# A change to a kernel

A Trainium2 kernel in raw Bass. Each change is traced through the code before it is run; then its result is given, and at the end why.

## The inputs

The reference program's inputs, by name, type and shape:

~~~text
x: float32 [1354, 512]
adj: float32 [1354, 1354]
L0_gnn_W1: float32 [512, 64]
L0_gnn_W2: float32 [64, 64]
L0_gnn_W3: float32 [512, 64]
L0_gnn_U1_0: float32 [512, 512]
L0_gnn_U1_1: float32 [512, 512]
L0_gnn_U2_0: float32 [512, 512]
L0_gnn_U2_1: float32 [512, 512]
L0_gnn_gamma: float32 [512]
L0_gnn_beta: float32 [512]
~~~

## The kernel

This version passes the check below. Parts that the changes do not touch are left out, as marked.

~~~python
from contextlib import ExitStack
import concourse.bass as bass
from concourse import mybir
F32 = mybir.dt.float32
F32R = mybir.dt.float32r
BF16 = mybir.dt.bfloat16
I32 = mybir.dt.int32
U32 = mybir.dt.uint32
ALU = mybir.AluOpType
ACT = mybir.ActivationFunctionType
AX = mybir.AxisListType
RMAX = bass.bass_isa.ReduceOp.max
P = 128
TOP_P = 0.9
LN_EPS = 1e-5
LAYER_EPS = 1e-5
HALVINGS = (3, 4)
ACT_TILES = 4
AHEAD = 2
AIMS = ((3.0, 3.0), (5.0, 4.0, 3.0))
ROUNDS = (1, 2)
MORE_ROUNDS = 2
CLIP = 0.03
def gnn_kernel(nc, x, adj, w1, w2, w3, u1_0, u1_1, u2_0, u2_1, gamma, beta, out):
    N, D = x.shape
    NT = -(-N // P)
    KB = D // P
    DA = w2.shape[0]
    LAST = N - (NT - 1) * P
    FULL = (NT - 1) * P
    NW = NT * P
    HALF = KB * D
    ALL_ROUNDS = -(-N // 8)
    FLOOR = (1 - TOP_P) * 0.999 / N
    CEILING = 1.001
    BT = 512 // P
    NB = -(-NT // BT)
    def batch(b):
        return range(b * BT, min((b + 1) * BT, NT))
    def rows(i):
        return P if i < NT - 1 else LAST
    def span(i):
        return slice(i * P, i * P + rows(i))
    chunks = [(a, min(a + 512, N)) for a in range(0, N, 512)]
    ctx = ExitStack()
    with ctx:
        def sb(name, shape, dt=F32):
            return ctx.enter_context(nc.sbuf_tensor(name, shape, dt))
        def sem(name):
            return ctx.enter_context(nc.semaphore(name))
        def dram(name, shape, dt):
            return nc.dram_tensor(name, shape, dt, kind="Internal").ap()
        panels_d = dram("panels_d", (NT, P, 2 * NW), F32)
        ht_d = dram("ht_d", (NT, P, 2 * D), F32)
        xat_d = dram("xat_d", (NT, P, 2 * D), F32)
        g_d = dram("g_d", (N, 2, D), F32)
        h_d = dram("h_d", (N, D), F32)
        part_d = dram("part_d", (N, D), F32)
        part2_d = dram("part2_d", (N, D), F32)
        x1_d = dram("x1_d", (N, D), F32)
        E = sb("E", [P, NT * N])
        XA = sb("XA", [P, 2 * NT * D], F32R)
        XB = sb("XB", [P, 2 * NT * D], F32R)
        PAN = sb("PAN", [P, 4 * HALF], F32R)
        AR = sb("AR", [P, 2 * N])
        X = sb("X", [P, 2 * (N + 8)])
        Q = sb("Q", [P, N], F32R)
        TR = sb("TR", [P, 2 * 2 * D], F32R)
        STG = sb("STG", [P, 4 * D])
        ident_r = sb("ident_r", [P, P], F32R)
        ident2_r = sb("ident2_r", [P, P], F32R)
        ident = ident_r[:, :].bitcast(F32)
        state = sb("state", [P, 13 * NT])
        mask = sb("mask", [P, 2 * NT], U32)
        cand = sb("cand", [P, 8])
        take = sb("take", [P, 8])
        cum = sb("cum", [P, 9])
        flag = sb("flag", [P, 2])
        small = sb("small", [P, 16])
        pairs = sb("pairs", [P, 16])
        variances, root_pair, scale_pair, shift_pair, means, temp_pair = (
            pairs[:, 2 * k:2 * k + 2] for k in range(6))
        y_mean_var, x1_mean_var = pairs[:, 12:14], pairs[:, 14:16]
        mean_vars = pairs[:, 12:16].rearrange("p (a c) -> p a c", c=2)
        act_scratch = small[:, 15:16]
        y_bn, x1_bn = small[:, 2:8], small[:, 8:14]
        turn = sb("turn", [P, 32], BF16)
        turned_flags = sb("turned_flags", [P, 32], BF16)
        S, T, lo, hi, m_lo, m_hi, t_try, m_try, nmax, rD, rowsum, colsum, rR = (
            state[:, k * NT:(k + 1) * NT] for k in range(13))
        lo_var, ln_rstd, ln_shift, up_f = nmax, m_hi, t_try, rD
        mean_var = state[:, 2 * NT:4 * NT]
        half_dinv = t_try
        positive = lo
        dinv = m_try
        minus_try, sign_sum = colsum, nmax
        up, down = mask[:, 0:NT], mask[:, NT:2 * NT]
        def Et(i):
# ... lines 99 to 163 left out
        g_loaded = sem("g_loaded")
        panel_loaded = [sem(f"panel_loaded{k}") for k in range(2)]
        part_loaded = [sem(f"part_loaded{k}") for k in range(2)]
        xin_loaded = [sem(f"xin_loaded{k}") for k in range(2)]
        gb_loaded = sem("gb_loaded")
        row2_loaded = [sem(f"row2_loaded{k}") for k in range(2)]
        x1_loaded = [sem(f"x1_loaded{k}") for k in range(2)]
        ht_stored = [sem(f"ht_stored{k}") for k in range(2)]
        tr_stored = [sem(f"tr_stored{k}") for k in range(2)]
        h_stored = sem("h_stored")
        panel_stored = [sem(f"panel_stored{k}") for k in range(2)]
        g_stored = sem("g_stored")
        part_stored = [sem(f"part_stored{k}") for k in range(2)]
        part2_stored = [sem(f"part2_stored{k}") for k in range(2)]
        x1_stored = [sem(f"x1_stored{k}") for k in range(2)]
        out_stored = [sem(f"out_stored{k}") for k in range(2)]
        ident_zeroed = sem("ident_zeroed")
        ident_made = sem("ident_made")
        idents_r_made = sem("idents_r_made")
        zeroed = sem("zeroed")
        big_zeroed = sem("big_zeroed")
        ln_var = sem("ln_var")
        ln_root = sem("ln_root")
        ln_scale = sem("ln_scale")
        h_made = sem("h_made")
        h_high = sem("h_high")
        h_low = sem("h_low")
        w1t_turned = sem("w1t_turned")
        w1t_copied = sem("w1t_copied")
        w12_made = sem("w12_made")
        wqk_high = sem("wqk_high")
        wqk_low = sem("wqk_low")
        u1_high = sem("u1_high")
        u1_low = sem("u1_low")
        u2_high = sem("u2_high")
        u2_low = sem("u2_low")
        turned = sem("turned")
        t_high = sem("t_high")
        t_low = sem("t_low")
        qk_made = sem("qk_made")
        qk_high = sem("qk_high")
        qk_low = sem("qk_low")
        logits_made = sem("logits_made")
        max_made = sem("max_made")
        exp_made = sem("exp_made")
        row_summed = sem("row_summed")
        rR_made = sem("rR_made")
        panel_turned = sem("panel_turned")
        panel_high = sem("panel_high")
        panel_low = sem("panel_low")
        product_made = sem("product_made")
        product_read = sem("product_read")
        g_made = sem("g_made")
        g_high = sem("g_high")
        g_low = sem("g_low")
        weights_made = sem("weights_made")
        flags_made = sem("flags_made")
        flags_joined = sem("flags_joined")
        v_made = sem("v_made")
        v_high = sem("v_high")
        v_low = sem("v_low")
        part_made = sem("part_made")
        rg_made = sem("rg_made")
        part2_made = sem("part2_made")
        dinv_root_in = sem("dinv_root_in")
        dinv_root = sem("dinv_root")
        var_made = sem("var_made")
        root_made = sem("root_made")
        scales_made = sem("scales_made")
        y_normed = sem("y_normed")
        x1_made = sem("x1_made")
        w_normed = sem("w_normed")
        w_high = sem("w_high")
        w_low = sem("w_low")
        both_summed = sem("both_summed")
        y1_made = sem("y1_made")
        y1_high = sem("y1_high")
        y1_low = sem("y1_low")
        last_made = sem("last_made")
        out_made = sem("out_made")
        act_own = sem("act_own")
        dve_own = sem("dve_own")
        pool_own = sem("pool_own")
        taken = sem("taken")
        try_made = sem("try_made")
        act_scratched = sem("act_scratched")
        act_evaluated = sem("act_evaluated")
        def uses(i):
            return i // 2 + 1
        def total(slot):
            return (NT - slot + 1) // 2
        def tr_stores(n):
            return sum(1 for m in range(n % 2, n + 1, 2) if m >= 2 * NT)
        def qk_count(i):
            return NB + i + 1
        def bank(n):
            return n % 2 if n < NT else 1
        def tile_used(eng, n):
            if n < 2 * NT:
                eng.wait_ge(g_made, n - NT + 1)
# ... lines 264 to 270 stand in the diff
            for i in range(NT):
                sp.dma_start(xh(i), x[span(i), :]).then_inc(x_loaded[i], 16)
                if i == 1:
                    sp.dma_start(stg(0)[:, 0:KB * DA].rearrange("p (k a) -> p k a", k=KB),
                                 w1.rearrange("(k p) a -> p k a", p=P)).then_inc(w_loaded, 16)
                    sp.dma_start(stg(1)[:, 0:KB * DA].rearrange("p (k a) -> p k a", k=KB),
                                 w3.rearrange("(k p) a -> p k a", p=P)).then_inc(w_loaded, 16)
                    sp.dma_start(stg(2)[0:DA, 0:DA], w2).then_inc(w_loaded, 16)
            for j, u in enumerate((u1_0, u1_1)):
                sp.dma_start(u1_raw(j).rearrange("p (k d) -> p k d", k=KB),
                             u.rearrange("(k p) d -> p k d", p=P)).then_inc(u_loaded, 16)
            for i in range(2):
                sp.dma_start(ar(i), adj[span(i), :]).then_inc(adj_loaded[i], 16)
            for i in range(NT):
                sp.wait_ge(h_made, i + 1)
                sp.dma_start(h_d[span(i), :], xh(i)).then_inc(h_stored, 16)
                sp.wait_ge(t_high, i + 1)
                sp.wait_ge(t_low, i + 1)
                for half in range(2):
                    sp.dma_start(ht_d[i, :, half * D:(half + 1) * D].rearrange("p (k c) -> p k c", k=KB),
                                 ht(i, half).bitcast(F32)).then_inc(ht_stored[i // BT % 2], 16)
            def store_g(i):
                sp.wait_ge(g_high, i + 1)
                sp.wait_ge(g_low, i + 1)
                o = KO + 4 * D
                sp.dma_start(g_d[span(i)], XB[0:rows(i), o:o + 2 * D].bitcast(F32).rearrange("p (a d) -> p a d", a=2)
                             ).then_inc(g_stored, 16)
            def load_ht(i):
                if i >= 2:
                    sp.wait_ge(g_made, i - 1)
                sp.dma_start(htl(i % 2).bitcast(F32), ht_d[i]).then_inc(ht_loaded[i % 2], 16)
            sp.wait_ge(logits_made, NT)
            sp.wait_ge(ht_stored[0], 32 * len([i for i in range(NT) if i // BT % 2 == 0]))
            sp.wait_ge(ht_stored[1], 32 * len([i for i in range(NT) if i // BT % 2 == 1]))
            load_ht(0)
            load_ht(1)
            for i in range(NT):
                if i + 2 < NT:
                    sp.wait_ge(panel_turned, i + 1)
                    sp.wait_ge(row_summed, i + 1)
                    sp.dma_start(ar(i + 2), adj[span(i + 2), :]).then_inc(adj_loaded[i % 2], 16)
                sp.wait_ge(panel_high, i + 1)
                sp.wait_ge(panel_low, i + 1)
                sp.dma_start(panels_d[i], PAN[:, (i % 2) * 2 * NW:(i % 2 + 1) * 2 * NW].bitcast(F32)).then_inc(panel_stored[i % 2], 16)
                if i >= 2:
                    store_g(i - 2)
                    if i < NT:
                        load_ht(i)
            store_g(NT - 2)
            store_g(NT - 1)
            sp.wait_ge(panel_turned, NT)
            sp.wait_ge(row_summed, NT)
            sp.dma_start(AR[:, 0:HALF].rearrange("p (k d) -> p k d", k=KB),
                         u2_0.rearrange("(k p) d -> p k d", p=P)).then_inc(u2_loaded, 16)
            for i in range(NT):
                n = 2 * NT + i
                sp.wait_ge(t_high, n + 1)
                sp.wait_ge(t_low, n + 1)
                sp.dma_start(xat_d[i], TR[:, (n % 2) * 2 * D:(n % 2 + 1) * 2 * D].bitcast(F32)).then_inc(tr_stored[n % 2], 16)
            def load_xat(i):
                n = 2 * NT + i
                if i < 2:
                    tile_used(sp, 3 * NT - 1)
                    sp.wait_ge(tr_stored[(3 * NT - 2) % 2], 16 * tr_stores(3 * NT - 2))
                    sp.wait_ge(tr_stored[(3 * NT - 1) % 2], 16 * tr_stores(3 * NT - 1))
                    sp.wait_ge(h_stored, 16 * NT)
                else:
                    sp.wait_ge(v_made, i - 1)
                sp.dma_start(TR[:, (i % 2) * 2 * D:(i % 2 + 1) * 2 * D].bitcast(F32), xat_d[i]).then_inc(xat_loaded[i % 2], 16)
            def load_h(i):
                if i >= 2:
                    sp.wait_ge(part_stored[i % 2], 16 * uses(i - 2))
                sp.dma_start(stg(i % 2, i), h_d[span(i), :]).then_inc(h_loaded[i % 2], 16)
# ... lines 344 to 498 left out
        def _(act):
# ... lines 500 to 593 left out
                    act.wait_ge(panel_stored[p % 2], 16 * uses(p - 2))
                if p == 2 * NT:
                    act.wait_ge(rg_made, NT)
                nc.scalar.copy(pan(p % 2, 0), BIG[p % 2][:, 0:NW]).then_inc(panel_high, 1)
            def g_high_part(i):
                act.wait_ge(g_made, i + 1)
                if i >= 1:
                    act.wait_ge(g_stored, 16 * i)
                nc.scalar.copy(gst(0, i), ACC[1][0:rows(i), :]).then_inc(g_high, 1)
            def product_out(p, scale):
                i = p % NT
                act.wait_ge(product_made, p + 1)
                if p >= 2:
                    act.wait_ge(turned, NT + p - 1)
                nc.scalar.activation(stg(2 + p % 2, i), ACC[0][0:rows(i), :], ACT.Copy,
                                     scale=scale[0:rows(i), i:i + 1]).then_inc(product_read, 1)
            row_sum(0)
            panel_high_part(0)
            for i in range(NT):
                if i + 1 < NT:
                    row_sum(i + 1)
                    panel_high_part(i + 1)
                if i >= 1:
                    t_high_part(NT + i - 1)
                act.wait_ge(rR_made, i + 1)
                product_out(i, rR)
                if i >= 1:
                    g_high_part(i - 1)
            t_high_part(2 * NT - 1)
            panel_high_part(NT)
            g_high_part(NT - 1)
            for i in range(NT):
                if i + 1 < NT:
                    panel_high_part(NT + i + 1)
                if i >= 1:
                    t_high_part(2 * NT + i - 1)
                act.wait_ge(weights_made, i + 1)
                product_out(NT + i, rD)
                if i >= 1:
                    qk_high_part(i - 1)
            t_high_part(3 * NT - 1)
            qk_high_part(NT - 1)
            def u2_high_part(j):
                act.wait_ge(u2_loaded, 16 * (j + 1))
                if j == 0:
                    act.wait_ge(product_made, 2 * NT)
                    act.wait_ge(qk_made, qk_count(NT - 1))
                nc.scalar.copy(u2(j, 0), AR[:, 0:HALF]).then_inc(u2_high, 1)
            u2_high_part(0)
            for i in range(NT):
                exps(1, i)
                if i == 6:
                    u2_high_part(1)
            def v_high_part(i):
                act.wait_ge(v_made, i + 1)
                nc.scalar.copy(nat(XB, 0, i), BIG[i % 2][0:rows(i), D:2 * D]).then_inc(v_high, 1)
            def act_evaluate(i):
                R = rows(i)
                for f, out_ in ((ACT.Relu, m_try), (ACT.Sign, sign_sum)):
                    scratched[0] += 1
                    if scratched[0] > 2:
                        act.wait_ge(act_scratched, scratched[0] - 2)
                    o = (scratched[0] % 2) * N
                    last = nc.scalar.activation(X[0:R, N + 8:2 * N + 8].bitcast(BF16)[:, o:o + N], Et(i), f,
                                                bias=minus_try[0:R, i:i + 1], accum_out=out_[0:R, i:i + 1])
                    last.then_inc(act_scratched, 1)
            scratched = [0]
            share = NT - ACT_TILES
            for r in range(HALVINGS[1] + len(AIMS[1])):
                act.wait_ge(try_made, r + 1)
                v_due = [i for i in range(NT) if r * share <= v_after[i] < (r + 1) * share]
                for k in range(ACT_TILES):
# ... lines 666 to 671 stand in the diff
            nc.scalar.activation(colsum, rowsum, ACT.Sqrt).then_inc(dinv_root, 1)
            def roots(t):
                act.wait_ge(var_made, t)
                nc.scalar.activation(root_pair, variances, ACT.Sqrt).then_inc(root_made, 1)
            def y_norm(i):
                act.wait_ge(scales_made, i + 1)
                R = rows(i)
                nc.scalar.activation(stg(i % 2, i), stg(i % 2, i), ACT.Identity, bias=shift_pair[0:R, 0:1],
                                     scale=scale_pair[0:R, 0:1]).then_inc(y_normed, 1)
            def wst(i):
                o = (2 + i % 2) * D
                return AR[0:rows(i), o:o + D]
            def w_parts(i):
                act.wait_ge(scales_made, i + 2)
                if i >= 2:
                    act.wait_ge(w_low, i - 1)
                R = rows(i)
                nc.scalar.activation(wst(i), stg(2 + i % 2, i), ACT.Relu, bias=shift_pair[0:R, 1:2],
                                     scale=scale_pair[0:R, 1:2]).then_inc(w_normed, 1)
                act.wait_ge(w_normed, i + 1)
                act.wait_ge(rg_made, NT)
                nc.scalar.copy(nat(XA, 0, i), wst(i)).then_inc(w_high, 1)
            def sum_high_part(p):
                i = p - 3 * NT
                act.wait_ge(both_summed, i + 1)
                act.wait_ge(product_made, p - 1)
                nc.scalar.copy(pan(p % 2, 0), col2(i)).then_inc(panel_high, 1)
            panel_high_part(2 * NT)
            for i in range(NT + 3):
                if 0 <= i - 2 < NT:
                    y_norm(i - 2)
                if 0 <= i - 3 < NT:
                    w_parts(i - 3)
                if i + 1 < NT:
                    panel_high_part(2 * NT + i + 1)
                if i > NT:
                    sum_high_part(2 * NT - 1 + i)
                if 1 <= i <= NT + 1:
                    roots(i)
            def y1_part(i):
                act.wait_ge(product_made, 3 * NT + i + 1)
                if i >= 2:
                    act.wait_ge(y1_low, i - 1)
                else:
                    act.wait_ge(x1_stored[i % 2], 16 * total(i % 2))
                    act.wait_ge(x1_stored[1 - i % 2], 16 * total(1 - i % 2))
                R = rows(i)
                nc.scalar.activation(stg(2 + i % 2, i), ACC[(3 * NT + i) % 2][0:R, :], ACT.Copy,
                                     scale=half_dinv[0:R, i:i + 1]).then_inc(product_read, 1)
                act.wait_ge(product_read, 3 * NT + i + 1)
                nc.scalar.copy(nat(XB, 0, i), stg(2 + i % 2, i)).then_inc(y1_high, 1)
            for i in range(NT):
                if 2 <= i + 1 < NT:
                    sum_high_part(3 * NT + i + 1)
                y1_part(i)
        @block.vector
        def _(dve):
            own = [0]
            def link(ins):
                own[0] += 1
                ins.then_inc(dve_own, 1)
                dve.wait_ge(dve_own, own[0])
            nc.vector.memset(state[:, :], 1.0)
            nc.vector.memset(mask[:, :], 0)
            nc.vector.memset(small[:, :], 1.0)
            nc.vector.memset(pairs[:, :], 1.0)
            nc.vector.memset(flag[:, :], 0.0)
            nc.vector.memset(cum[:, :], 0.0)
            for k in range(2):
                nc.vector.memset(X[:, k * (N + 8) + N:(k + 1) * (N + 8)], 0.0)
            nc.vector.memset(ACC[0][:, :], 0.0)
            nc.vector.memset(ACC[1][:, :], 0.0).then_inc(zeroed, 1)
# ... lines 744 to 845 left out
            def rg1_step(i):
                if 0 <= i - 2 < NT:
                    g_low_part(i - 2)
                if 0 <= i + 1 < NT:
                    row_scale(i + 1)
                    column_sum(i + 1)
                    panel_low_part(i + 1)
                if 0 <= i - 1 < NT:
                    t_low_part(NT + i - 1)
# ... lines 855 to 897 left out
            def interpolate(aim):
# ... lines 899 to 904 left out
                link(nc.vector.tensor_scalar(t_try, t_try, CLIP, 1 - CLIP, ALU.max, ALU.min))
                link(nc.vector.tensor_tensor(t_try, t_try, m_try, ALU.mult))
                link(nc.vector.tensor_tensor(t_try, t_try, hi, ALU.add))
            def search(s, between):
# ... lines 909 to 915 left out
                for r in range(HALVINGS[s] + len(AIMS[s])):
                    if r < HALVINGS[s]:
                        halve()
                    else:
                        interpolate(AIMS[s][r - HALVINGS[s]])
                    if s:
                        nc.vector.tensor_scalar(minus_try, t_try, -1.0, None, ALU.mult).then_inc(try_made, 1)
                    for i in range(NT - ACT_TILES * s):
                        evaluate(i)
                        between(n)
                        n += 1
                    if s:
                        dve.wait_ge(act_evaluated, r + 1)
                        a = slice(NT - ACT_TILES, NT)
                        link(nc.vector.scalar_tensor_tensor(out=sign_sum[:, a], in0=sign_sum[:, a], scalar=float(N),
                                                            in1=t_try[:, a], op0=ALU.add, op1=ALU.mult))
                        link(nc.vector.scalar_tensor_tensor(out=m_try[:, a], in0=sign_sum[:, a], scalar=0.5,
                                                            in1=m_try[:, a], op0=ALU.mult, op1=ALU.add))
                    narrow()
            def round_of_eight(i, sync):
                R = rows(i)
                sync(nc.vector.max(cand[0:R, :], xs(i)))
                sync(nc.vector.tensor_tensor_scan(cum[0:R, 1:9], cand[0:R, :], cand[0:R, :], cum[0:R, 0:1],
                                                  ALU.add, ALU.max))
                sync(nc.vector.scalar_tensor_tensor(out=take[0:R, :], in0=cum[0:R, 0:8], scalar=T[0:R, i:i + 1],
                                                    in1=cand[0:R, :], op0=ALU.is_lt, op1=ALU.mult,
                                                    accum_out=small[0:R, 0:1]))
                nc.vector.tensor_copy(cum[0:R, 0:1], cum[0:R, 8:9])
                nc.vector.tensor_tensor(rD[0:R, i:i + 1], rD[0:R, i:i + 1], small[0:R, 0:1], ALU.add)
                sync(nc.vector.match_replace(xs(i, pad=True), take[0:R, :], xs(i, pad=True), 0.0))
            def choose(s, i):
                R = rows(i)
                if i >= 2:
                    dve.wait_ge(weights_made, NT * s + i - 1)
                if i == 1 and s == 0:
                    dve.wait_ge(row_summed, NT)
                if i == NT - 1:
                    nc.vector.memset(flag[:, 0:1], 0.0)
                link(nc.vector.scalar_tensor_tensor(out=xs(i), in0=Et(i), scalar=hi[0:R, i:i + 1], in1=Et(i),
                                                    op0=ALU.is_le, op1=ALU.mult, accum_out=small[0:R, 0:1]))
                nc.vector.tensor_tensor(cum[0:R, 0:1], S[0:R, i:i + 1], small[0:R, 0:1], ALU.subtract)
                link(nc.vector.tensor_tensor(rD[0:R, i:i + 1], S[0:R, i:i + 1], small[0:R, 0:1], ALU.subtract))
                for _ in range(ROUNDS[s]):
                    round_of_eight(i, link)
                nc.vector.tensor_tensor(flag[0:R, 0:1], cum[0:R, 0:1], T[0:R, i:i + 1],
                                        ALU.is_lt).then_inc(flags_made, 1)
            def drained(ins):
                dve.drain()
            def weigh(s, i):
                R = rows(i)
                dve.wait_ge(flags_joined, NT * s + i + 1)
                short = dve.value_load(flag[0:1, 1:2].bitcast(I32), min_val=0, max_val=2 ** 30)
                with dve.If(short > 0):
                    with dve.Fori(0, MORE_ROUNDS):
                        round_of_eight(i, drained)
                    nc.vector.memset(turn[:, :], 0.0)
                    dve.drain()
                    nc.vector.tensor_tensor(turn[0:R, 0:1], cum[0:R, 0:1], T[0:R, i:i + 1], ALU.is_lt)
                    dve.drain()
                    nc.vector.transpose(turned_flags[:, :], turn[:, :])
                    dve.drain()
                    nc.vector.tensor_reduce(small[:, 1:2], turned_flags[:, :], AX.X, ALU.max)
                    dve.drain()
                    counts = [dve.value_load(small[q:q + 1, 1:2].bitcast(I32), min_val=0, max_val=2 ** 30)
                              for q in range(0, P, 32)]
                    for q in range(4):
                        with dve.If(counts[q] > 0):
                            with dve.Fori(0, ALL_ROUNDS):
                                round_of_eight(i, drained)
                            dve.drain()
                        dve.drain()
                if s == 0:
                    link(nc.vector.reciprocal(rD[0:R, i:i + 1], rD[0:R, i:i + 1]))
                    nc.vector.tensor_tensor(Et(i), Et(i), xs(i), ALU.subtract).then_inc(weights_made, 1)
                else:
                    nc.vector.reciprocal(rD[0:R, i:i + 1], rD[0:R, i:i + 1]).then_inc(taken, 1)
            row_scale(0)
# ... lines 993 to 1017 stand in the diff
                    panel_low_part(NT + i + 1)
            qk_low_part(NT - 2)
            t_low_part(3 * NT - 1)
            qk_low_part(NT - 1)
            for i in range(NT):
                row_max(1, i)
                if i in (1, 7):
                    u2_low_part(i // 7)
            evals = (NT - ACT_TILES) * (HALVINGS[1] + len(AIMS[1]))
            rg2_after = [v_after[-1] + 8 + 5 * i for i in range(NT)]
            def between1(n):
                if n in v_after:
                    v_step(v_after.index(n))
                if n in rg2_after:
                    rg2_step(rg2_after.index(n))
            search(1, between1)
            left = [i for i in range(NT) if rg2_after[i] >= evals]
            def rest(n):
                for _ in range(min(n, len(left))):
                    rg2_step(left.pop(0))
            rest(1)
            for j in range(AHEAD + 2):
                choose(1, j)
                rest(1 + j % 2)
                if j < AHEAD + 1:
                    weigh(1, j)
            rest(NT)
            link(nc.vector.tensor_scalar(positive, rowsum, 0.0, None, ALU.is_gt))
            link(nc.vector.tensor_scalar(rowsum, rowsum, 1e-30, None, ALU.max))
            nc.vector.tensor_copy(nmax, rowsum).then_inc(dinv_root_in, 1)
            dve.wait_ge(dinv_root, 1)
            inverse_root(dinv, rowsum, colsum, nmax)
            link(nc.vector.tensor_tensor(dinv, dinv, positive, ALU.mult))
            link(nc.vector.tensor_scalar(half_dinv, dinv, 0.5, None, ALU.mult))
            def statistics(t):
                i = t - 2
                if 0 <= i < NT:
                    R = rows(i)
                    dve.wait_ge(x1_made, i + 1)
                    link(nc.vector.bn_stats(x1_bn[0:R, :], stg(2 + i % 2, i)))
                i = t - 1
                if 0 <= i < NT:
                    R = rows(i)
                    dve.wait_ge(product_made, 2 * NT + i + 1)
                    dve.wait_ge(part_loaded[i % 2], 16 * (total(i % 2) + uses(i)))
                    dve.wait_ge(taken, i + 1)
                    nc.vector.scalar_tensor_tensor(out=stg(i % 2, i), in0=ACC[i % 2][0:R, :], scalar=rD[0:R, i:i + 1],
                                                   in1=stg(i % 2, i), op0=ALU.mult, op1=ALU.add).then_inc(product_read, 1)
                    dve.wait_ge(product_read, 2 * NT + i + 1)
                    link(nc.vector.bn_stats(y_bn[0:R, :], stg(i % 2, i)))
                    nc.vector.bn_aggr(y_mean_var[0:R, :], y_bn[0:R, :])
                i = t - 2
                if 0 <= i < NT:
                    R = rows(i)
                    nc.vector.bn_aggr(x1_mean_var[0:R, :], x1_bn[0:R, :])
                dve.drain()
                nc.vector.tensor_copy(means, mean_vars[:, :, 0])
                nc.vector.tensor_scalar(variances, mean_vars[:, :, 1], LN_EPS, None, ALU.add).then_inc(var_made, 1)
            def scales(t):
                dve.wait_ge(root_made, t)
                if t >= 2:
                    dve.wait_ge(y_normed, min(t - 1, NT))
                if t >= 3:
                    dve.wait_ge(w_normed, t - 2)
                inverse_root(scale_pair, variances, root_pair, temp_pair)
                i = t - 2
                if 0 <= i < NT:
                    R = rows(i)
                    link(nc.vector.tensor_tensor(scale_pair[0:R, 1:2], scale_pair[0:R, 1:2], dinv[0:R, i:i + 1], ALU.mult))
                nc.vector.scalar_tensor_tensor(out=shift_pair, in0=means, scalar=-1.0, in1=scale_pair,
                                               op0=ALU.mult, op1=ALU.mult).then_inc(scales_made, 1)
            def both(i):
# ... lines 1090 to 1102 left out
            for i in range(NT + 3):
                if i + 1 + AHEAD < NT:
                    weigh(1, i + 1 + AHEAD)
# ... lines 1106 to 1109 left out
                if i + 2 + AHEAD < NT:
                    choose(1, i + 2 + AHEAD)
# ... lines 1112 to 1129 left out
        def _(pe):
# ... lines 1131 to 1196 left out
                                                start=(half == 0), stop=(half == 1))
                last.then_inc(logits_made, 1)
            for i in range(NT):
                logits(0, i)
            def turn_panel(p, src):
                R = rows(p % NT)
                for k in range(NT):
                    c = rows(k)
                    last = nc.tensor.transpose(BIG[p % 2][0:c, k * P:k * P + R], src[:, k * P:k * P + c],
                                               ident[0:R, 0:R])
                last.then_inc(panel_turned, 1)
            def graph_product(i, slot, rhs, acc, also=None, ready=None, blocks=(0, NT)):
                R = rows(i)
                n = 3 * NT + (2 if also is not None else 0)
                m = n - 3 * (NT - blocks[0]) if blocks[0] else 0
                if also is not None and blocks[0] == 0:
                    for half in range(2):
                        nc.tensor.matmul(acc[0:R, :], also[0:R, 0:R], nat(rhs, half, i), start=(m == 0), stop=False)
                        m += 1
                for k in range(*blocks):
                    c = rows(k)
                    if ready is not None:
                        pe.wait_ge(ready, k + 1)
                    for ph, rh in PASSES:
                        last = nc.tensor.matmul(acc[0:R, :], pan(slot, ph)[0:c, k * P:k * P + R], nat(rhs, rh, k),
                                                start=(m == 0), stop=(m == n - 1))
                        m += 1
                return last
            def g_tile(i):
                n = NT + i
                pe.wait_ge(t_high, n + 1)
                pe.wait_ge(t_low, n + 1)
                pe.wait_ge(ht_loaded[i % 2], 16 * uses(i))
                R = rows(i)
                m = 0
                for j in range(2):
                    for th, uh in PASSES:
                        for k in range(KB):
                            o = th * D + k * P
                            lhs = htl(i % 2)[:, o:o + P] if j == 0 else tr(n % 2, th, k)
                            last = nc.tensor.matmul(ACC[1][0:R, :], lhs[:, 0:R], u1(j, uh, k), start=(m == 0),
                                                    stop=(m == 6 * KB - 1))
                            m += 1
                last.then_inc(g_made, 1)
            def panel_of_adj(i):
                pe.wait_ge(adj_loaded[i % 2], 16 * uses(i))
                if i < 2:
                    pe.wait_ge(exp_made, NT)
                else:
                    pe.wait_ge(panel_high, i - 1)
                    pe.wait_ge(panel_low, i - 1)
                turn_panel(i, ar(i))
            def turn_product(n, i):
                pe.wait_ge(product_read, n - NT + 1)
                turn_tile(n, stg(2 + (n - NT) % 2, i), i)
            def panel_of_weights(p):
                i = p % NT
                pe.wait_ge(weights_made, p - NT + 1)
                if i >= 2 or p < 2 * NT:
                    pe.wait_ge(panel_high, p - 1)
                    pe.wait_ge(panel_low, p - 1)
                else:
                    pe.wait_ge(part_made, NT)
                    pe.wait_ge(v_low, NT)
                turn_panel(p, Et(i))
            panel_of_adj(0)
            for i in range(NT):
                if i + 1 < NT:
                    panel_of_adj(i + 1)
                if i >= 1:
                    if i >= 2:
                        pe.wait_ge(g_low, i - 1)
                    turn_product(NT + i - 1, i - 1)
                pe.wait_ge(panel_high, i + 1)
                pe.wait_ge(panel_low, i + 1)
                pe.wait_ge(product_read, i) if i else None
                graph_product(i, i % 2, XA, ACC[0], also=ident_r).then_inc(product_made, 1)
                if i == 1:
                    pe.wait_ge(u1_low, 2)
                if i >= 1:
                    g_tile(i - 1)
            pe.wait_ge(g_low, NT - 1)
            turn_product(2 * NT - 1, NT - 1)
            panel_of_weights(NT)
            g_tile(NT - 1)
            for i in range(NT):
                if i + 1 < NT:
                    panel_of_weights(NT + i + 1)
                if i >= 1:
                    if i == 1:
                        pe.wait_ge(g_low, NT)
                    else:
                        pe.wait_ge(qk_low, qk_count(i - 2))
                    turn_product(2 * NT + i - 1, i - 1)
                pe.wait_ge(panel_high, NT + i + 1)
                pe.wait_ge(panel_low, NT + i + 1)
                pe.wait_ge(product_read, NT + i)
                graph_product(i, (NT + i) % 2, XA, ACC[0]).then_inc(product_made, 1)
                if i >= 1:
                    project(i - 1, 2 * NT + i - 1)
            pe.wait_ge(qk_low, qk_count(NT - 2))
            turn_product(3 * NT - 1, NT - 1)
            project(NT - 1, 3 * NT - 1)
            for i in range(NT):
                logits(1, i)
            pe.wait_ge(u2_high, 2)
            pe.wait_ge(u2_low, 2)
            for i in range(NT):
                R = rows(i)
                pe.wait_ge(xat_loaded[i % 2], 16 * uses(i))
                if i < 2:
                    pe.wait_ge(exp_made, 2 * NT)
                else:
                    pe.wait_ge(part_made, i - 1)
                    pe.wait_ge(v_low, i - 1)
                for j in range(2):
                    m = 0
                    for th, uh in PASSES:
                        for k in range(KB):
                            last = nc.tensor.matmul(BIG[i % 2][0:R, j * D:(j + 1) * D], tr(i % 2, th, k)[:, 0:R],
                                                    u2(j, uh, k), start=(m == 0), stop=(m == 3 * KB - 1))
                            m += 1
                last.then_inc(v_made, 1)
            pe.wait_ge(g_loaded, 64)
            pe.wait_ge(product_read, 2 * NT)
            for i in range(NT):
                pe.wait_ge(panel_loaded[i % 2], 16 * uses(i))
                if i >= 2:
                    pe.wait_ge(part2_made, i - 1)
                graph_product(i, i % 2, XA, ACC[i % 2], also=ident_r).then_inc(rg_made, 1)
            panel_of_weights(2 * NT)
            for i in range(NT):
                p = 2 * NT + i
                if i + 1 < NT:
                    panel_of_weights(p + 1)
                pe.wait_ge(panel_high, p + 1)
                pe.wait_ge(panel_low, p + 1)
                if i < 2:
                    pe.wait_ge(part2_made, NT)
                else:
                    pe.wait_ge(product_read, p - 1)
                graph_product(i, p % 2, XB, ACC[i % 2]).then_inc(product_made, 1)
            def panel_of_adj2(i):
                pe.wait_ge(row2_loaded[i % 2], 48 * uses(i))
                if i < 2:
                    pe.wait_ge(panel_low, 3 * NT)
                    pe.wait_ge(panel_high, 3 * NT)
                else:
                    pe.wait_ge(both_summed, i - 1)
                turn_panel(3 * NT + i, row2(i))
            panel_of_adj2(0)
            panel_of_adj2(1)
            EARLY = NT - 2
            for blocks in ((0, EARLY), (EARLY, NT)):
                for i in range(2):
# ... lines 1352 to 1354 left out
                    pe.wait_ge(product_read, p - 1)
# ... lines 1356 to 1361 left out
            for i in range(2, NT):
# ... lines 1363 to 1367 left out
                pe.wait_ge(product_read, p - 1)
                graph_product(i, p % 2, XA, ACC[p % 2], also=ident2_r).then_inc(product_made, 1)
            for i in range(NT):
# ... lines 1371 to 1373 left out
                if i < 2:
                    pe.wait_ge(product_read, 4 * NT - 1 + i)
# ... lines 1376 to 1394 left out
~~~

## The check

Each version is built for the chip and then run in the instruction-level simulator with its race detector on. The run must end, and the outputs must be finite and agree with the reference within bounds. A version can fail by a data race, a semaphore race, a deadlock, NaN or inf, wrong values, a read of memory that it has not written, or a refusal by the build. The simulator fills memory that was never written with NaN and refuses most reads of bytes that still belong to an earlier tile.

## Change 1, to the kernel above

~~~diff
--- before.py
+++ after.py
@@ -264,7 +264,7 @@
             else:
                 eng.wait_ge(qk_made, qk_count(n - 2 * NT))
         u1_first_tile = (NT * D) // N
-        v_after = [2 + 2 * i for i in range(NT)]
+        v_after = [1 + 9 * i // 5 for i in range(NT)]
         block = ctx.enter_context(nc.Block())
         @block.sync
         def _(sp):
@@ -666,6 +666,8 @@
                     if k < len(v_due):
                         v_high_part(v_due[k])
                     act_evaluate(NT - ACT_TILES + k)
+                for i in v_due[ACT_TILES:]:
+                    v_high_part(i)
                 act.wait_ge(act_scratched, scratched[0])
                 nc.scalar.copy(act_scratch, act_scratch).then_inc(act_evaluated, 1)
             act.wait_ge(dinv_root_in, 1)
@@ -993,25 +995,31 @@
             column_sum(0)
             panel_low_part(0)
             every0 = HALVINGS[0] + len(AIMS[0])
+            first_left = -(-NT * (HALVINGS[0] + len(AIMS[0])) // every0)
             def between0(n):
                 if n % every0 == 0 and n // every0 < NT:
                     rg1_step(n // every0)
             search(0, between0)
+            for i in range(first_left, NT - 1):
+                rg1_step(i)
             choose(0, 0)
+            rg1_step(NT - 1)
+            weigh(0, 0)
             rg1_step(NT)
-            weigh(0, 0)
             choose(0, 1)
             panel_low_part(NT)
+            weigh(0, 1)
+            choose(0, 2)
             rg1_step(NT + 1)
             link(nc.vector.tensor_tensor(rowsum, colsum, rowsum, ALU.add))
             link(nc.vector.tensor_scalar(rowsum, rowsum, 0.5, 1.0, ALU.mult, ALU.add))
             for i in range(NT):
-                if i + 1 < NT:
-                    weigh(0, i + 1)
+                if i + 2 < NT:
+                    weigh(0, i + 2)
                 if i >= 2:
                     qk_low_part(i - 2)
-                if i + 2 < NT:
-                    choose(0, i + 2)
+                if i + 3 < NT:
+                    choose(0, i + 3)
                 if i >= 1:
                     t_low_part(2 * NT + i - 1)
                 if i + 1 < NT:
~~~

### Trace

1. The diff, hunk by hunk.
   - `v_after` goes from `2 + 2 * i` to `1 + 9 * i // 5`. It times `v_step` on VectorE, `v_high_part` on ScalarE, and through `v_after[-1]` also `rg2_after`. Touched: BIG, XB, v_high, v_low, rg_made, part2_made.
   - ScalarE gets a loop over `v_due[ACT_TILES:]`.
   - VectorE gets `first_left`, a loop `range(first_left, NT - 1)`, and a call `rg1_step(NT - 1)` after `choose(0, 0)`. `weigh(0, 0)` moves ahead of `rg1_step(NT)`. Touched: ACC[1], TR, the g staging in XB, g_low, t_low.
   - `weigh(0, 1)` and `choose(0, 2)` move ahead of `rg1_step(NT + 1)`, and the loop indices shift by one. Touched: X, cum, flag, small, rD, E, weights_made, flags_made, flags_joined.

2. Size of NT. `u2_low_part(i // 7)` is called for i in (1, 7) and PE waits `u2_low, 2`, so NT is at least 8. 8, 9 and 10 are used below.

3. `v_after`, NT = 10: 1, 2, 4, 6, 8, 10, 11, 13, 15, 17, with share 6. Round 0 holds 1, 2, 4; round 1 holds 6, 8, 10, 11; round 2 holds 13, 15, 17. At most four fall in a round, so the new ScalarE loop is empty. NT = 9 (share 5) gives 3, 2, 3, 1; NT = 8 (share 4) gives 2, 2, 3, 1. Every tile is handled in its own round on both engines, as `n // share` is the round provided n starts at 0 (that line is left out).

4. Can the denser v schedule deadlock? PE's tile i needs `part_made, i - 1` and `v_low, i - 1`, which VectorE gives in `v_step(i - 2)`, at an earlier n. ScalarE in round r waits `try_made, r + 1` and then `v_made`, besides `act_scratched` for its own earlier instructions. VectorE waits `act_evaluated, r + 1` only after its round's steps. For v tiles 3 to 6 in round 1 (NT = 10), `v_high_part(3)` and `v_high_part(4)` depend on `v_step(1)` and `v_step(2)`, done in round 0; later ones on steps of the same round, which need from ScalarE only its earlier copies. No cycle among the printed waits.

5. `rg2_after`, NT = 10: 17 + 8 + 5i = 25, 30, 35, 40, 45 and on; evals is 6 * 7 = 42. Entries 4 to 9 go to `left`, and `rest(NT)` empties it. Each step still runs once, in order.

6. How many `rg1_step` calls does search 0 already make? `every0 = 3 + 2 = 5`. `search(0, ...)` evaluates NT tiles in each of 5 rounds, so n runs 0 to 5NT - 1. `between0` fires at n = 0, 5, ..., 5(NT - 1), and `n // every0 < NT` admits all of them. With NT = 10: n = 0 gives step 0, n = 25 step 5, n = 45 step 9. So steps 0 to NT - 1 all run inside the search.

7. `first_left = -(-NT * 5 // 5) = NT`. The loop `range(NT, NT - 1)` is empty, consistent with step 6. But the next added line, `rg1_step(NT - 1)` after `choose(0, 0)`, is unconditional. For NT = 10, step 9 runs at n = 45 and again here. The old code went straight to `rg1_step(NT)`.

8. What does the second call do? In printed lines with i = NT - 1: `g_low_part(NT - 3)` again; the `row_scale`/`column_sum`/`panel_low_part` group is skipped since i + 1 = NT; `t_low_part(2 * NT - 2)` again. The bodies of these helpers, and any rest of `rg1_step`, are left out. Their roles follow from the consumers: one g_low increment per tile (`wait_ge(g_low, i + 1)` in `store_g(i)`), one t_low increment per turned tile, and low halves beside `gst(0, i)` and `tr(n % 2, ...)`. A low half must come from the PSUM value, ACC[1] for g and for turned tiles with n >= NT by `bank`.

9. Could the duplicate block or be harmless? Its semaphores already stand at or above their targets, since all were met the first time, so it does not block. Concerning ACC[1]: PE, after the first `t_low_part(2NT - 2)` and t_high, passes `pe.wait_ge(t_low, n + 1)` in `g_tile(NT - 2)` with n = 2NT - 2 and writes ACC[1] with `start=(m == 0)`. Does VectorE wait for that write before the duplicate read? The first wait it needs on `g_made, NT - 1` belongs to `g_low_part(NT - 2)`, in `rg1_step(NT)`, which is later. The duplicate for tile NT - 3 can demand only `g_made, NT - 2`. `choose(0, 0)` waits on nothing from PE. So the duplicate's read of ACC[1] and the g matmuls are unordered. The Trainium skill's PSUM page says such accesses to one bank × quadrant are not arbitrated.

10. More accesses of the same call. The second `t_low_part(2NT - 2)` rewrites the low half of TR slot 0 while `g_tile(NT - 2)` reads `tr(n % 2, th, k)`; PE had its permission from the first increment and VectorE has no wait for g_made NT - 1. The second `g_low_part(NT - 3)` rewrites the one g staging area in XB, which `store_g(NT - 3)` was released to read by the first increment; the ordering wait for that store, if any, would be the one for the next tile.

11. Counts. After the proper `g_low_part(NT - 3)`, g_low is NT - 2; the duplicate makes it NT - 1. PE's `pe.wait_ge(g_low, NT - 1)` before `turn_product(2 * NT - 1, ...)` then passes before the real `g_low_part(NT - 2)` has read ACC[1], and the transpose may overwrite g. `store_g(NT - 2)` likewise can leave early. t_low is one ahead too, so `wait_ge(t_low, 2 * NT)` is met before the last tile's low half exists. These increments come from one engine in order, so the counts read as early releases, and the damage is to data. Extra counts do not stall a `wait_ge`.

12. The reordered choose/weigh. New order: choose 0, weigh 0, choose 1, weigh 1, choose 2, then in the loop weigh 2, choose 3, ... up to choose NT - 1 at i = NT - 4 and weigh NT - 1 at i = NT - 3. Each weigh still precedes the next choose, so cum, flag and small are not overwritten early. `choose(0, 3)` waits `weights_made, 2`, given by `weigh(0, 1)`. `choose(0, 1)` waits `row_summed, NT`, which no later VectorE step feeds. This part closes; Pool's join is left out.

13. Weighing: the v timing and the choose/weigh move hold on the printed lines. The repeated `rg1_step(NT - 1)` is certain for any NT. Its first effect is an unordered access to ACC[1], TR slot 0 and the g staging, which the race detector should report before any output is compared. Wrong g values would follow if it did not. The forecast is a failure by a data race.

Verdict before the run: it fails with a data race (chance of passing: 4 in 100).

### Result

The version failed with a data race.

~~~text
PsumBankConflict: PSUM bank conflict (core 0): DVE READ(ACC1) and the earlier Activation READ(ACC1) both use PSUM bank 7, partitions 0-31, and nothing orders them: the earlier instruction is Activation instruction #114 and engine DVE is only synchronized with Activation instructions through #112.
Prior Instruction I-1168 : ACT TensorCopy wait:S[g_stored]>=144 out=[dt.float32r@XB_set+10240:[[11264, 128], [1, 512]]] in=[dt.float32@ACC1_set:[[512, 128], [1, 512]]]  update:S[g_high]++1
Current Instruction I-2309 : DVE TensorTensor wait:S[g_high]>=9 out=[dt.float32r@XB_set+10752:[[11264, 128], [1, 512]]] in=[dt.float32@ACC1_set:[[512, 128], [1, 512]], dt.float32@XB_set+10240:[[11264, 128], [1, 512]]] op=AluOpType.subtract  update:S[g_low]++1
~~~

## Trying a fix

Steps 7 to 9 found the repeated `rg1_step(NT - 1)`. The message names another reader: XB's width 11264 fits NT = 11, D = 512, so `g_high>=9` is the repeated `g_low_part(8)`, and `g_stored>=144` is ScalarE's `g_high_part(9)`. A repair must run every step once.

~~~diff
--- before.py
+++ after.py
@@ -1004,5 +1004,6 @@
                 rg1_step(i)
             choose(0, 0)
-            rg1_step(NT - 1)
+            if first_left < NT:
+                rg1_step(NT - 1)
             weigh(0, 0)
             rg1_step(NT)
~~~

With `first_left` equal to NT, the guard is false, so steps 0 to NT - 1 run only in the search and g_low and t_low rise once per tile. The guard still serves a search that leaves steps over. The risk lies in what the race hid: `weigh(0, 1)` and `choose(0, 2)` ahead of `rg1_step(NT + 1)`, and the denser v steps, whose bodies are left out. The printed waits form no cycle, so a pass is likely. Chance of passing: 85 in 100.

The patched version passed the check.

The run confirms, in the simulator since the patched version was not run on a chip, that without the repeat no race is left. It cures the fault: `every0` is the same expression as the evaluations per tile in `first_left`, so `first_left` is NT and the guarded call never runs. That gives up the step between `choose(0, 0)` and `weigh(0, 0)`. The body of `g_low_part` is left out, but the message shows its wait for `g_high` at 9, and the printed lines of `rg1_step` place the call. That the message's instruction is the second run of `g_low_part(8)` is inferred, and the pass without the repeat bears it out.

## Why change 1 failed

The Trainium skill's PSUM page gives the rule: two engines on one bank × quadrant, two reads included, raise `PSUM_COLLISION` when they overlap. A chip is exposed to that. Before the change, each tile's low part ran once, and its g_low increment released `store_g`, whose g_stored increment in turn let `g_high_part` of the next tile read ACC[1]. A repeated low part comes after that release and is outside the chain.

The trace in hindsight. The forecast was right. Step 7 decided it, with step 6's count. Step 9 named the g matmuls as the other party on ACC[1]; the message names the ScalarE copy of the next tile, on the same bank. Steps 2 to 6 tried NT = 8, 9 or 10; with 11, the rounds hold 4, 4 and 3 v tiles, so the ScalarE loop is still empty. Steps 8 to 11 rested on helper bodies left out; the message confirms the g_high wait, the ACC1 read and the g_low increment. The TR overwrite and the early releases were not shown by the run, and the patched version, without the repeat, has neither. Its pass also agrees with steps 4 and 12: the v timing and the whole choose/weigh move, `weigh(0, 0)` ahead of `rg1_step(NT)` included, stand together in the simulator, though none was tested alone.

To carry over. When steps of a software pipeline are moved out of a loop to run after it, count which indices the loop's own condition already ran: a repeated step finds its waits already met, so it is ordered against nothing newer and its increments run one ahead.
